# A change to a kernel

A Trainium2 kernel in raw Bass. Each change is traced through the code before it is run; then its result is given, and at the end why.

## The inputs

From the reference program:

~~~python
kernel_name = 'mk_conv_seq_d2_conv_nhwc512_r2_66afb5'
~~~

The reference program's inputs, by name, type and shape:

~~~text
x: float32 [2, 32, 32, 256]
L0_conv_gamma: float32 [256]
L0_conv_beta: float32 [256]
L0_conv_wq: float32 [256, 256]
L0_conv_bq: float32 [256]
L0_conv_wk: float32 [256, 256]
L0_conv_bk: float32 [256]
L0_conv_wv: float32 [256, 256]
L0_conv_bv: float32 [256]
L0_conv_wp: float32 [256, 256]
L0_conv_bp: float32 [256]
L1_conv_gn_gamma: float32 [256]
L1_conv_gn_beta: float32 [256]
L1_conv_wq: float32 [256, 256]
L1_conv_bq: float32 [256]
L1_conv_wk: float32 [256, 256]
L1_conv_bk: float32 [256]
L1_conv_wv: float32 [256, 256]
L1_conv_bv: float32 [256]
L1_conv_wo: float32 [256, 256]
L1_conv_bo: float32 [256]
~~~

## The kernel

This version passes the check below.

~~~python
from contextlib import ExitStack
import concourse.bass as bass
from concourse import mybir
F32 = mybir.dt.float32
F32R = mybir.dt.float32r
ALU = mybir.AluOpType
ACT = mybir.ActivationFunctionType
AX_X = mybir.AxisListType.X
P = 128
GROUPS = 32
EPS = (1e-5, 1e-6)
BANK = 512
VECTORS = ("gamma", "beta", "bq", "bk", "bv", "bp")
def two_attention_layers(nc, x, layers, vectors, out):
    IMAGES, N, C = x.shape
    LAYERS = len(layers)
    UNITS = IMAGES * LAYERS
    KC = C // P
    NB = N // P
    HALVES = N // BANK
    BPH = NB // HALVES
    PER_GROUP = C // GROUPS
    WX = C + 2
    SCALE = 1.0 / 16.0
    NV = len(VECTORS)
    TQ = KC * HALVES
    NR = NB // 2
    assert C == 256 and N == 1024 and IMAGES == 2 and LAYERS == 2
    x_rows = x.rearrange("b (p k) c -> b p k c", k=NB)
    bp_of_layers = vectors.rearrange("(l v) c -> v l c", v=NV)[VECTORS.index("bp"):VECTORS.index("bp") + 1, :, :]
    out_rows = out.rearrange("b (p k) c -> b p k c", k=NB)
    with ExitStack() as ctx:
        def sb(name, shape, dt=F32):
            return ctx.enter_context(nc.sbuf_tensor(name, shape, dt))
        def ps(name, shape):
            return ctx.enter_context(nc.psum_tensor(name, shape, F32))
        def sem(name):
            return ctx.enter_context(nc.semaphore(name))
        ident = sb("ident", [P, P])
        group_mean = sb("group_mean", [P, P])
        minus_half = sb("minus_half", [P, KC])
        xnat = sb("xnat", [P, IMAGES, NB, C])
        w_raw = {(l, k): sb(f"w_{k}{l}", [P, KC, C]) for l in range(LAYERS) for k in ("wq", "wk", "wv", "wp")}
        vec_rows = sb("vec_rows", [LAYERS * NV, C])
        vec_cols = sb("vec_cols", [P, KC, LAYERS * NV])
        bp_wide = sb("bp_wide", [P, LAYERS, C])
        wqT = sb("wqT", [P, LAYERS, KC, C])
        wkT_bk = sb("wkT_bk", [P, LAYERS, KC, C + 1])
        wvT = sb("wvT", [P, LAYERS, KC, C])
        A_hi = sb("A_hi", [P, LAYERS, KC, C], F32R)
        A_lo = sb("A_lo", [P, LAYERS, KC, C], F32R)
        Ac_hi = sb("Ac_hi", [P, KC, C], F32R)
        Ac_lo = sb("Ac_lo", [P, KC, C], F32R)
        Wx_hi = sb("Wx_hi", [P, LAYERS, KC, WX], F32R)
        Wx_lo = sb("Wx_lo", [P, LAYERS, KC, WX], F32R)
        U0, D0, NATT = 0, KC, KC + 1
        att_all = sb("att_all", [P, LAYERS, NATT])
        att = sb("att", [P, NATT])
        eps_all = sb("eps_all", [P, LAYERS])
        eps = sb("eps", [P, 1])
        gamma_beta = sb("gamma_beta", [P, KC, 2])
        out_bias = sb("out_bias", [P, LAYERS, C])
        xstat = sb("xstat", [P, NB, C])
        xraw = sb("xraw", [P, KC, N])
        xn = sb("xn", [P, KC, N])
        xn_hi = sb("xn_hi", [P, KC, N], F32R)
        xn_lo = sb("xn_lo", [P, KC, N], F32R)
        t_hi = sb("t_hi", [P, KC, N + P], F32R)
        t_lo = sb("t_lo", [P, KC, N + P], F32R)
        tb_hi = sb("tb_hi", [P, 2, KC, P], F32R)
        tb_lo = sb("tb_lo", [P, 2, KC, P], F32R)
        V = sb("V", [P, NB, 2 * C], F32R)
        w_row = sb("w_row", [P, NB])
        probs = sb("probs", [P, 2, N])
        pT_hi = sb("pT_hi", [P, 2, NB, P], F32R)
        pT_lo = sb("pT_lo", [P, 2, NB, P], F32R)
        neg_max = sb("neg_max", [P, 2])
        exp_bias = sb("exp_bias", [P, 2])
        row_sum = sb("row_sum", [P, NB])
        row_inv = sb("row_inv", [P, 2])
        part_out = sb("part_out", [P, 2, C])
        bn = sb("bn", [P, KC, NR, 6])
        mv = sb("mv", [P, KC, 2])
        gmean = sb("gmean", [P, KC])
        dev = sb("dev", [P, KC])
        dev2 = sb("dev2", [P, KC])
        var_c = sb("var_c", [P, KC])
        var_e = sb("var_e", [P, KC])
        r0 = sb("r0", [P, KC])
        r0sq = sb("r0sq", [P, KC])
        r_err = sb("r_err", [P, KC])
        rstd = sb("rstd", [P, KC])
        gain = sb("gain", [P, KC])
        gain_mean = sb("gain_mean", [P, KC])
        shift = sb("shift", [P, KC])
        S = [ps(f"S{i}", [P, N]) for i in range(2)]
        T0 = ps("T0", [P, BANK])
        T1 = ps("T1", [P, BANK])
        O = ps("O", [P, BANK])
        X = ps("X", [P, BANK])
        PT = [T0, T1]
        T_RING = [T0, T1, O, X]
        V_RING = [T0, T1, O]
        ld_x = [[sem(f"ld_x{b}_{r}") for r in range(NR)] for b in range(IMAGES)]
        ld_w = {(l, k): sem(f"ld_{k}{l}") for l in range(LAYERS) for k in ("wq", "wk", "wv", "wp")}
        ld_vec = sem("ld_vec")
        ld_bp = sem("ld_bp")
        stored = sem("stored")
        po_const = sem("po_const")
        po_block = sem("po_block")
        po_bk = sem("po_bk")
        po_norm = sem("po_norm")
        po_resid = sem("po_resid")
        po_unit = sem("po_unit")
        po_r0 = sem("po_r0")
        pe_vec = sem("pe_vec")
        pe_wT = sem("pe_wT")
        pe_A = sem("pe_A")
        pe_Wx = sem("pe_Wx")
        pe_small = sem("pe_small")
        pe_xT = sem("pe_xT")
        pe_gm = sem("pe_gm")
        pe_gv = sem("pe_gv")
        pe_t = sem("pe_t")
        pe_S = sem("pe_S")
        pe_V = sem("pe_V")
        pe_pT = sem("pe_pT")
        pe_O = sem("pe_O")
        ac_xstat = sem("ac_xstat")
        ac_wT = sem("ac_wT")
        ac_A = sem("ac_A")
        ac_Wx = sem("ac_Wx")
        ac_xT = sem("ac_xT")
        ac_t = sem("ac_t")
        ac_V = sem("ac_V")
        ac_P = sem("ac_P")
        ac_pT = sem("ac_pT")
        ac_xh = sem("ac_xh")
        dv_const = sem("dv_const")
        dv_vec = sem("dv_vec")
        dv_A = sem("dv_A")
        dv_Wx = sem("dv_Wx")
        dv_small = sem("dv_small")
        dv_bn = sem("dv_bn")
        dv_stat = sem("dv_stat")
        dv_t = sem("dv_t")
        dv_V = sem("dv_V")
        dv_max = sem("dv_max")
        dv_bias = sem("dv_bias")
        dv_pT = sem("dv_pT")
        dv_inv = sem("dv_inv")
        dv_part = sem("dv_part")
        dv_O = sem("dv_O")
        dv_xn = sem("dv_xn")
        dv_xl = sem("dv_xl")
        FIRST = 1
        AGGR, DEV, DEV2, VARC, VARE, R0SQ, RERR, RSTD, GAIN, GMUL, SHIFT = range(1, 12)
        STAT = SHIFT
        block = ctx.enter_context(nc.Block())
        @block.sync
        def _(sp):
            def load_image(b):
                for r in range(NR):
                    sp.dma_start(xnat[:, b, 2 * r:2 * r + 2, :], x_rows[b, :, 2 * r:2 * r + 2, :]).then_inc(ld_x[b][r], 16)
            def load_weights(l, names):
                for name in names:
                    sp.dma_start(w_raw[l, name][:], layers[l][name].rearrange("(k p) d -> p k d", p=P)
                                 ).then_inc(ld_w[l, name], 16)
            load_weights(0, ("wq", "wk"))
            load_image(0)
            load_weights(0, ("wv", "wp"))
            sp.dma_start(bp_wide[:], bp_of_layers.to_broadcast([P, LAYERS, C])).then_inc(ld_bp, 16)
            for l in range(1, LAYERS):
                load_weights(l, ("wq", "wk", "wv", "wp"))
            for b in range(1, IMAGES):
                load_image(b)
            with sp.Fori(0, IMAGES) as b:
                for i in range(NB):
                    sp.wait_ge(dv_O, FIRST + b * NB + (UNITS - IMAGES) * NB + i + 1)
                    sp.dma_start(out_rows[bass.ds(b, 1), :, i:i + 1, :], xnat[:, bass.ds(b, 1), i:i + 1, :]
                                 ).then_inc(stored, 16)
            sp.wait_ge(stored, 16 * IMAGES * NB)
        @block.gpsimd
        def _(pool):
            nc.gpsimd.memset(ident[:], 1.0).then_inc(po_const, 1)
            nc.gpsimd.memset(group_mean[:], 1.0 / PER_GROUP).then_inc(po_const, 1)
            pool.wait_ge(po_const, 2)
            nc.gpsimd.affine_select(out=ident[:], in_=ident[:], compare_op=ALU.is_equal, fill=0.0, base=0,
                                    pattern=[[-1, P]], channel_multiplier=1).then_inc(po_const, 1)
            gv = group_mean[:, :].rearrange("p (g j) -> p g j", j=PER_GROUP)
            nc.gpsimd.affine_select(out=gv, in_=gv, compare_op=ALU.is_ge, fill=0.0, base=0,
                                    pattern=[[-PER_GROUP, P // PER_GROUP], [0, PER_GROUP]],
                                    channel_multiplier=1).then_inc(po_const, 1)
            pool.wait_ge(po_const, 4)
            nc.gpsimd.affine_select(out=gv, in_=gv, compare_op=ALU.is_ge, fill=0.0, base=PER_GROUP - 1,
                                    pattern=[[PER_GROUP, P // PER_GROUP], [0, PER_GROUP]],
                                    channel_multiplier=-1).then_inc(po_const, 1)
            def layer_of(tile, l):
                return tile[:, bass.ds(l, 1)].rearrange("p a k c -> p (a k) c")
            def norm_parameters(l):
                nc.gpsimd.tensor_copy(eps[:], eps_all[:, bass.ds(l, 1)])
                nc.gpsimd.tensor_copy(gamma_beta[:], vec_cols[:, :, bass.ds(l * NV, 2)]).then_inc(po_norm, 1)
            def power(v):
                pool.wait_ge(dv_stat, v * STAT + VARE)
                nc.gpsimd.tensor_tensor(r0[:], var_e[:], minus_half[:], ALU.pow).then_inc(po_r0, 1)
            def unit_constants(l):
                nc.gpsimd.tensor_copy(att[:], att_all[:, bass.ds(l, 1), :].rearrange("p a n -> p (a n)"))
                nc.gpsimd.tensor_copy(Ac_hi[:], layer_of(A_hi, l)).then_inc(po_unit, 1)
                nc.gpsimd.tensor_copy(Ac_lo[:], layer_of(A_lo, l)).then_inc(po_unit, 1)
            pool.wait_ge(dv_const, 1)
            pool.wait_ge(dv_vec, 1)
            for l in range(LAYERS):
                nc.gpsimd.tensor_copy(wkT_bk[:, l, :, C], vec_cols[:, :, l * NV + VECTORS.index("bk")]).then_inc(po_bk, 1)
            norm_parameters(0)
            power(0)
            pool.wait_ge(ac_A, KC)
            nc.gpsimd.tensor_copy(A_hi[:, 0], Ac_hi[:])
            pool.wait_ge(dv_A, KC)
            nc.gpsimd.tensor_copy(A_lo[:, 0], Ac_lo[:]).then_inc(po_unit, 1)
            pool.wait_ge(dv_small, 1)
            nc.gpsimd.tensor_copy(att[:], att_all[:, 0, :]).then_inc(po_unit, 1)
            pool.wait_ge(pe_xT, NR)
            pool.wait_ge(dv_small, LAYERS)
            pool.wait_ge(dv_A, LAYERS * KC)
            def t_block(u, i, parity):
                for src, dst in ((t_hi, tb_hi), (t_lo, tb_lo)):
                    nc.gpsimd.tensor_copy(dst[:, parity], src[:, :, bass.ds(i * P, P)]).then_inc(po_block, 1)
            def residual(u, i):
                rows = xnat[:, bass.ds(u % IMAGES, 1), bass.ds(i, 1), :].rearrange("p a b c -> p (a b) c")
                nc.gpsimd.tensor_tensor(rows, rows, out_bias[:, bass.ds(u // IMAGES, 1), :], ALU.add).then_inc(po_resid, 1)
            def unit(u, last):
                if not last:
                    norm_parameters((u + 1) // IMAGES)
                pool.wait_ge(dv_t, u * TQ + TQ)
                pool.wait_ge(dv_O, FIRST + u * NB)
                residual(u, 0)
                t_block(u, 2, 0)
                residual(u, 1)
                if not last:
                    power(u + 1)
                with pool.Fori(0, NB // 2 - 1) as j:
                    for k in range(2):
                        i = 2 * j + k
                        pool.wait_ge(pe_S, u * NB + i + 2)
                        t_block(u, i + 3, 1 - k)
                        residual(u, i + 2)
                if not last:
                    pool.wait_ge(dv_V, u * NB + NB)
                    unit_constants((u + 1) // IMAGES)
            with pool.Fori(0, UNITS - 1) as u:
                unit(u, False)
            unit(UNITS - 1, True)
        @block.scalar
        def _(act):
            act.dma_start(vec_rows[:], vectors).then_inc(ld_vec, 16)
            def raw_rows(v, r, bank):
                act.wait_ge(pe_xT, v * NR + r + 1)
                nc.scalar.copy(xraw[:, :, 2 * r * P:2 * (r + 1) * P], bank.rearrange("p (k n) -> p k n", k=KC)
                               ).then_inc(ac_xT, 1)
            def weight_transposed(l, n):
                bank, dst = ((T0, wqT[:, l]), (T1, wkT_bk[:, l, :, 0:C]), (O, wvT[:, l]))[n]
                act.wait_ge(pe_wT, 3 * l + n + 1)
                nc.scalar.copy(dst, bank[:, :].rearrange("p (k c) -> p k c", k=KC)).then_inc(ac_wT, 1)
            def A_high(l, k):
                act.wait_ge(pe_A, KC * l + k + 1)
                nc.scalar.activation((A_hi[:, l] if l else Ac_hi)[:, k, :], S[0][:, k * BANK:k * BANK + C],
                                     ACT.Identity, scale=SCALE)
                nc.scalar.activation(Wx_hi[:, l, k, C:C + 1], S[0][:, k * BANK + C:k * BANK + C + 1],
                                     ACT.Identity, scale=SCALE).then_inc(ac_A, 1)
            def Wx_high(l):
                for k in range(KC):
                    act.wait_ge(pe_Wx, KC * l + k + 1)
                    nc.scalar.copy(Wx_hi[:, l, k, 0:C], S[1][:, k * BANK:k * BANK + C]).then_inc(ac_Wx, 1)
            def xn_high(v, pieces=range(TQ)):
                for q in pieces:
                    h, k = divmod(q, KC)
                    act.wait_ge(dv_xn, v * TQ + q + 1)
                    cols = slice(h * BANK, (h + 1) * BANK)
                    nc.scalar.copy(xn_hi[:, k, cols], xn[:, k, cols]).then_inc(ac_xh, 1)
            weight_transposed(0, 0)
            weight_transposed(0, 1)
            for r in range(NR):
                raw_rows(0, r, S[1][:, (r % 2) * BANK:(r % 2 + 1) * BANK])
                if r == 1:
                    A_high(0, 0)
            A_high(0, 1)
            weight_transposed(0, 2)
            weight_transposed(1, 0)
            weight_transposed(1, 1)
            Wx_high(0)
            weight_transposed(1, 2)
            xn_high(0)
            A_high(1, 0)
            A_high(1, 1)
            Wx_high(1)
            for r in range(NR):
                act.wait_ge(ld_x[1][r], 16)
            def v_high(u, m):
                act.wait_ge(pe_V, u * NB + m + 1)
                nc.scalar.copy(V[:, m, 0:C], V_RING[m % 3][:, 0:C]).then_inc(ac_V, 1)
            def exponentials(u, i, parity):
                act.wait_ge(dv_bias, u * NB + i + 1)
                nc.scalar.activation(probs[:, parity, :], S[parity][:], ACT.Exp, bias=exp_bias[:, parity:parity + 1],
                                     accum_out=row_sum[:, bass.ds(i, 1)]).then_inc(ac_P, 1)
            def p_high(u, i, parity):
                for h in range(HALVES):
                    act.wait_ge(pe_pT, (u * NB + i) * HALVES + h + 1)
                    nc.scalar.copy(pT_hi[:, parity, h * BPH:(h + 1) * BPH, :],
                                   PT[h][:, :].rearrange("p (m n) -> p m n", m=BPH)).then_inc(ac_pT, 1)
            def unit(u, last):
                if not last:
                    act.wait_ge(dv_O, FIRST + u * NB)
                for q in range(TQ):
                    if not last:
                        nc.scalar.copy(xstat[:, 2 * q:2 * q + 2, :], xnat[:, bass.ds((u + 1) % IMAGES, 1), 2 * q:2 * q + 2, :]
                                       .rearrange("p a b c -> p (a b) c")).then_inc(ac_xstat, 1)
                    h, k = divmod(q, KC)
                    act.wait_ge(pe_t, u * TQ + q + 1)
                    nc.scalar.activation(t_hi[:, k, h * BANK:(h + 1) * BANK], T_RING[q][:], ACT.Identity,
                                         bias=att[:, U0 + k:U0 + k + 1]).then_inc(ac_t, 1)
                for m in range(NB):
                    v_high(u, m)
                    if not last and m % 2 == 0:
                        raw_rows(u + 1, m // 2, X[:])
                    if m == 4:
                        exponentials(u, 0, 0)
                p_high(u, 0, 0)
                exponentials(u, 1, 1)
                with act.Fori(0, NB // 2 - 1) as j:
                    for k in range(2):
                        i = 2 * j + k
                        p_high(u, i + 1, 1 - k)
                        exponentials(u, i + 2, k)
                p_high(u, NB - 1, 1)
                if not last:
                    xn_high(u + 1)
            with act.Fori(0, UNITS - 1) as u:
                unit(u, False)
            unit(UNITS - 1, True)
        @block.vector
        def _(dve):
            nc.vector.memset(minus_half[:], -0.5)
            for t in (t_hi, t_lo):
                nc.vector.memset(t[:, :, N:].bitcast(F32), 0.0)
            for l in range(LAYERS):
                nc.vector.memset(eps_all[:, l:l + 1], EPS[l])
                for wx in (Wx_hi, Wx_lo):
                    last = nc.vector.memset(wx[:, l, :, C + 1:WX].bitcast(F32), 0.0)
            last.then_inc(dv_const, 1)
            dve.wait_ge(dv_const, 1)
            def statistics_of(v, r):
                dve.wait_ge(ac_xT, v * NR + r + 1)
                for k in range(KC):
                    last = nc.vector.bn_stats(bn[:, k, r, :], xraw[:, k, 2 * r * P:2 * (r + 1) * P])
                last.then_inc(dv_bn, 1)
            def A_low(l, k):
                hi, lo = (A_hi[:, l], A_lo[:, l]) if l else (Ac_hi, Ac_lo)
                dve.wait_ge(ac_A, KC * l + k + 1)
                nc.vector.scalar_tensor_tensor(lo[:, k, :], S[0][:, k * BANK:k * BANK + C], SCALE,
                                               hi[:, k, :].bitcast(F32), ALU.mult, ALU.subtract)
                nc.vector.scalar_tensor_tensor(Wx_lo[:, l, k, C:C + 1], S[0][:, k * BANK + C:k * BANK + C + 1], SCALE,
                                               Wx_hi[:, l, k, C:C + 1].bitcast(F32), ALU.mult, ALU.subtract
                                               ).then_inc(dv_A, 1)
            def Wx_low(l, k):
                dve.wait_ge(ac_Wx, KC * l + k + 1)
                nc.vector.tensor_tensor(Wx_lo[:, l, k, 0:C], S[1][:, k * BANK:k * BANK + C],
                                        Wx_hi[:, l, k, 0:C].bitcast(F32), ALU.subtract).then_inc(dv_Wx, 1)
            def biases(l, bank):
                dve.wait_ge(pe_small, l + 1)
                nc.vector.tensor_scalar(att_all[:, l, :], bank[:, C:C + NATT], SCALE, None, ALU.mult)
                nc.vector.tensor_tensor(out_bias[:, l, :], bank[:, 0:C], bp_wide[:, l, :], ALU.add).then_inc(dv_small, 1)
            def group_statistics(v):
                at = v * STAT
                for k in range(KC):
                    last = nc.vector.bn_aggr(mv[:, k, :], bn[:, k, :, :].rearrange("p b s -> p (b s)"))
                last.then_inc(dv_stat, 1)
                dve.wait_ge(pe_gm, v + 1)
                nc.vector.tensor_copy(gmean[:], X[:, 0:KC])
                dve.wait_ge(dv_stat, at + AGGR)
                nc.vector.tensor_tensor(dev[:], mv[:, :, 0], X[:, 0:KC], ALU.subtract).then_inc(dv_stat, 1)
                dve.wait_ge(dv_stat, at + DEV)
                nc.vector.tensor_tensor(dev2[:], dev[:], dev[:], ALU.mult).then_inc(dv_stat, 1)
                dve.wait_ge(dv_stat, at + DEV2)
                nc.vector.tensor_tensor(var_c[:], dev2[:], mv[:, :, 1], ALU.add).then_inc(dv_stat, 1)
            def variance(v):
                dve.wait_ge(pe_gv, v + 1)
                dve.wait_ge(po_norm, v + 1)
                nc.vector.tensor_scalar(var_e[:], X[:, 0:KC], eps[:], None, ALU.add).then_inc(dv_stat, 1)
            def affine_map(v):
                at = v * STAT
                dve.wait_ge(po_r0, v + 1)
                nc.vector.tensor_tensor(r0sq[:], r0[:], r0[:], ALU.mult).then_inc(dv_stat, 1)
                dve.wait_ge(dv_stat, at + R0SQ)
                nc.vector.scalar_tensor_tensor(r_err[:], r0sq[:], -0.5, var_e[:], ALU.mult, ALU.mult).then_inc(dv_stat, 1)
                dve.wait_ge(dv_stat, at + RERR)
                nc.vector.scalar_tensor_tensor(rstd[:], r_err[:], 1.5, r0[:], ALU.add, ALU.mult).then_inc(dv_stat, 1)
                dve.wait_ge(dv_stat, at + RSTD)
                nc.vector.tensor_tensor(gain[:], rstd[:], gamma_beta[:, :, 0], ALU.mult).then_inc(dv_stat, 1)
                dve.wait_ge(dv_stat, at + GAIN)
                nc.vector.tensor_tensor(gain_mean[:], gain[:], gmean[:], ALU.mult).then_inc(dv_stat, 1)
                dve.wait_ge(dv_stat, at + GMUL)
                nc.vector.tensor_tensor(shift[:], gamma_beta[:, :, 1], gain_mean[:], ALU.subtract).then_inc(dv_stat, 1)
            def normalise(v):
                dve.wait_ge(dv_stat, v * STAT + SHIFT)
                for h in range(HALVES):
                    normalise_half(h)
            def normalise_half(h):
                for k in range(KC):
                    cols = slice(h * BANK, (h + 1) * BANK)
                    nc.vector.tensor_scalar(xn[:, k, cols], xraw[:, k, cols], gain[:, k:k + 1], shift[:, k:k + 1],
                                            ALU.mult, ALU.add).then_inc(dv_xn, 1)
            def xn_low(v, h):
                for k in range(KC):
                    dve.wait_ge(ac_xh, v * TQ + h * KC + k + 1)
                    cols = slice(h * BANK, (h + 1) * BANK)
                    nc.vector.tensor_tensor(xn_lo[:, k, cols], xn[:, k, cols], xn_hi[:, k, cols].bitcast(F32),
                                            ALU.subtract).then_inc(dv_xl, 1)
            dve.wait_ge(pe_vec, 1)
            nc.vector.tensor_copy(vec_cols[:], O[:, 0:KC * LAYERS * NV].rearrange("p (k r) -> p k r", k=KC)
                                  ).then_inc(dv_vec, 1)
            statistics_of(0, 0)
            statistics_of(0, 1)
            A_low(0, 0)
            statistics_of(0, 2)
            statistics_of(0, 3)
            dve.wait_ge(dv_bn, NR)
            A_low(0, 1)
            group_statistics(0)
            variance(0)
            Wx_low(0, 0)
            affine_map(0)
            Wx_low(0, 1)
            dve.wait_ge(dv_stat, SHIFT)
            normalise_half(0)
            normalise_half(1)
            dve.wait_ge(ld_bp, 16)
            biases(0, X)
            xn_low(0, 0)
            xn_low(0, 1)
            biases(1, O)
            for k in range(KC):
                A_low(1, k)
            for k in range(KC):
                Wx_low(1, k)
            dve.wait_ge(dv_small, LAYERS)
            dve.wait_ge(dv_Wx, LAYERS * KC)
            nc.vector.memset(w_row[:], 0.0).then_inc(dv_O, FIRST)
            def v_low(u, m):
                bank = V_RING[m % 3]
                dve.wait_ge(ac_V, u * NB + m + 1)
                nc.vector.tensor_tensor(V[:, m, C:2 * C], bank[:, 0:C], V[:, m, 0:C].bitcast(F32), ALU.subtract)
                nc.vector.tensor_scalar(w_row[:, m:m + 1], bank[:, C:C + 1], att[:, D0:D0 + 1], None, ALU.add
                                        ).then_inc(dv_V, 1)
            def row_max(u, i, parity):
                dve.wait_ge(pe_S, u * NB + i + 1)
                nc.vector.tensor_reduce(neg_max[:, parity:parity + 1], S[parity][:], AX_X, ALU.max, negate=True
                                        ).then_inc(dv_max, 1)
            def bias_of(u, i, parity, first=False):
                dve.wait_ge(dv_V, u * NB + (i + 1 if first else NB))
                dve.wait_ge(dv_max, u * NB + i + 1)
                w = w_row[:, bass.ds(i, 1)]
                nc.vector.scalar_tensor_tensor(exp_bias[:, parity:parity + 1], neg_max[:, parity:parity + 1], w, w,
                                               ALU.subtract, ALU.add).then_inc(dv_bias, 1)
            def p_low(u, i, parity):
                for h in range(HALVES):
                    dve.wait_ge(ac_pT, (u * NB + i) * HALVES + h + 1)
                    nc.vector.tensor_tensor(pT_lo[:, parity, h * BPH:(h + 1) * BPH, :],
                                            PT[h][:, :].rearrange("p (m n) -> p m n", m=BPH),
                                            pT_hi[:, parity, h * BPH:(h + 1) * BPH, :].bitcast(F32),
                                            ALU.subtract).then_inc(dv_pT, 1)
            def output(u, i, parity, bank):
                nc.vector.reciprocal(row_inv[:, parity:parity + 1], row_sum[:, bass.ds(i, 1)]).then_inc(dv_inv, 1)
                dve.wait_ge(dv_inv, u * NB + i + 1)
                dve.wait_ge(pe_O, u * NB + i + 1)
                dve.wait_ge(po_resid, u * NB + i + 1)
                rows = xnat[:, bass.ds(u % IMAGES, 1), bass.ds(i, 1), :].rearrange("p a b c -> p (a b c)")
                inv = row_inv[:, parity:parity + 1]
                nc.vector.scalar_tensor_tensor(part_out[:, parity, :], bank[:, C:2 * C], inv, rows,
                                               ALU.mult, ALU.add).then_inc(dv_part, 1)
                dve.wait_ge(dv_part, u * NB + i + 1)
                nc.vector.scalar_tensor_tensor(rows, bank[:, 0:C], inv, part_out[:, parity, :],
                                               ALU.mult, ALU.add).then_inc(dv_O, 1)
            def unit(u, last):
                for q in range(TQ):
                    h, k = divmod(q, KC)
                    dve.wait_ge(ac_t, u * TQ + q + 1)
                    cols = slice(h * BANK, (h + 1) * BANK)
                    nc.vector.scalar_tensor_tensor(t_lo[:, k, cols], T_RING[q][:], att[:, U0 + k:U0 + k + 1],
                                                   t_hi[:, k, cols].bitcast(F32), ALU.add, ALU.subtract
                                                   ).then_inc(dv_t, 1)
                row_max(u, 0, 0)
                for m in range(NB):
                    if not last and m == NB - 1:
                        dve.wait_ge(dv_bn, (u + 1) * NR + NR)
                    v_low(u, m)
                    if m == 0:
                        bias_of(u, 0, 0, first=True)
                    if not last and m % 2 == 0:
                        statistics_of(u + 1, m // 2)
                if not last:
                    group_statistics(u + 1)
                row_max(u, 1, 1)
                bias_of(u, 1, 1, first=True)
                if not last:
                    variance(u + 1)
                p_low(u, 0, 0)
                if not last:
                    affine_map(u + 1)
                    normalise(u + 1)
                with dve.Fori(0, NB // 2 - 1) as j:
                    for k in range(2):
                        i = 2 * j + k
                        row_max(u, i + 2, k)
                        bias_of(u, i + 2, k)
                        p_low(u, i + 1, 1 - k)
                        output(u, i, k, O)
                p_low(u, NB - 1, 1)
                if not last:
                    xn_low(u + 1, 0)
                output(u, NB - 2, 0, X)
                if not last:
                    xn_low(u + 1, 1)
                output(u, NB - 1, 1, O)
            with dve.Fori(0, UNITS - 1) as u:
                unit(u, False)
            unit(UNITS - 1, True)
        @block.tensor
        def _(pe):
            def passes(bank, pairs, start=True):
                todo = [(lo_s, hi_m) for (_, lo_s), (hi_m, _) in pairs]
                todo += [p for (hi_s, _), (hi_m, lo_m) in pairs for p in ((hi_s, lo_m), (hi_s, hi_m))]
                for n, (stationary, moving) in enumerate(todo):
                    last = nc.tensor.matmul(bank, stationary, moving, start=(n == 0), stop=(n == len(todo) - 1))
                return last
            def transpose_weight(l, n):
                name, bank = (("wq", T0), ("wk", T1), ("wv", O))[n]
                pe.wait_ge(ld_w[l, name], 16)
                if l:
                    pe.wait_ge(ac_wT, n + 1)
                for kd in range(KC):
                    for kc in range(KC):
                        last = nc.tensor.transpose(bank[:, kd * C + kc * P:kd * C + (kc + 1) * P],
                                                   w_raw[l, name][:, kc, kd * P:(kd + 1) * P], ident[:])
                last.then_inc(pe_wT, 1)
            def A_product(l, mc):
                pe.wait_ge(ac_wT, 3 * l + 2)
                pe.wait_ge(po_bk, l + 1)
                if l:
                    pe.wait_ge(dv_A, mc + 1)
                for kd in range(KC):
                    last = nc.tensor.matmul(S[0][:, mc * BANK:mc * BANK + C + 1], wqT[:, l, kd, mc * P:(mc + 1) * P],
                                            wkT_bk[:, l, kd, :], start=(kd == 0), stop=(kd == KC - 1))
                last.then_inc(pe_A, 1)
            def Wx_product(l, mc):
                pe.wait_ge(ac_wT, 3 * l + 3)
                pe.wait_ge(ld_w[l, "wp"], 16)
                if l:
                    pe.wait_ge(dv_Wx, mc + 1)
                else:
                    pe.wait_ge(ac_xT, NR - KC + mc + 1)
                for kd in range(KC):
                    last = nc.tensor.matmul(S[1][:, mc * BANK:mc * BANK + C], wvT[:, l, kd, mc * P:(mc + 1) * P],
                                            w_raw[l, "wp"][:, kd, :], start=(kd == 0), stop=(kd == KC - 1))
                last.then_inc(pe_Wx, 1)
            def biases(l, bank):
                pe.wait_ge(ld_w[l, "wp"], 16)
                def wide(name, kd):
                    r = l * NV + VECTORS.index(name)
                    return vec_cols[:, kd, r:r + 1].to_broadcast([P, P])
                for kd in range(KC):
                    nc.tensor.matmul(bank[:, 0:C], wide("bv", kd), w_raw[l, "wp"][:, kd, :], start=(kd == 0), stop=(kd == KC - 1))
                for mc in range(KC):
                    for kd in range(KC):
                        r = l * NV + VECTORS.index("bq")
                        nc.tensor.matmul(bank[:, C + mc:C + mc + 1], wkT_bk[:, l, kd, mc * P:(mc + 1) * P],
                                         vec_cols[:, kd, r:r + 1], start=(kd == 0), stop=(kd == KC - 1))
                for kd in range(KC):
                    r = l * NV + VECTORS.index("bk")
                    last = nc.tensor.matmul(bank[:, C + D0:C + D0 + 1], wide("bq", kd), vec_cols[:, kd, r:r + 1],
                                            start=(kd == 0), stop=(kd == KC - 1))
                last.then_inc(pe_small, 1)
            def transpose_rows(bank, rows, r):
                for k in range(KC):
                    for i in range(2):
                        last = nc.tensor.transpose(bank[:, (2 * k + i) * P:(2 * k + i + 1) * P],
                                                   rows[:, 2 * r + i, k * P:(k + 1) * P], ident[:])
                last.then_inc(pe_xT, 1)
            def mean_of_groups(v):
                pe.wait_ge(ac_xT, v * NR + NR)
                pe.wait_ge(dv_stat, v * STAT + AGGR)
                nc.tensor.matmul(X[:, 0:KC], group_mean[:], mv[:, :, 0], start=True, stop=True).then_inc(pe_gm, 1)
            def variance_of_groups(v):
                pe.wait_ge(dv_stat, v * STAT + VARC)
                nc.tensor.matmul(X[:, 0:KC], group_mean[:], var_c[:], start=True, stop=True).then_inc(pe_gv, 1)
            pe.wait_ge(po_const, 5)
            transpose_weight(0, 0)
            pe.wait_ge(ld_vec, 16)
            for k in range(KC):
                last = nc.tensor.transpose(O[:, k * LAYERS * NV:(k + 1) * LAYERS * NV],
                                           vec_rows[:, k * P:(k + 1) * P], ident[0:LAYERS * NV, 0:LAYERS * NV])
            last.then_inc(pe_vec, 1)
            transpose_weight(0, 1)
            for r in range(NR):
                pe.wait_ge(ld_x[0][r], 16)
                if r >= 2:
                    pe.wait_ge(ac_xT, r - 1)
                transpose_rows(S[1][:, (r % 2) * BANK:(r % 2 + 1) * BANK], xnat[:, 0], r)
                if r == 1:
                    A_product(0, 0)
            A_product(0, 1)
            pe.wait_ge(dv_vec, 1)
            transpose_weight(0, 2)
            transpose_weight(1, 0)
            transpose_weight(1, 1)
            mean_of_groups(0)
            Wx_product(0, 0)
            variance_of_groups(0)
            Wx_product(0, 1)
            transpose_weight(1, 2)
            pe.wait_ge(dv_stat, VARE)
            biases(0, X)
            pe.wait_ge(ac_wT, 6)
            biases(1, O)
            for mc in range(KC):
                A_product(1, mc)
            for mc in range(KC):
                Wx_product(1, mc)
            def t_product(u):
                pe.wait_ge(po_unit, u * 2 + 2)
                for q in range(TQ):
                    h, k = divmod(q, KC)
                    cols = slice(h * BANK, (h + 1) * BANK)
                    if k == 0:
                        pe.wait_ge(dv_xl, u * TQ + (h + 1) * KC)
                    if q == 2:
                        pe.wait_ge(dv_O, FIRST + u * NB)
                    passes(T_RING[q][:], [((Ac_hi[:, kc, k * P:(k + 1) * P], Ac_lo[:, kc, k * P:(k + 1) * P]),
                                           (xn_hi[:, kc, cols], xn_lo[:, kc, cols])) for kc in range(KC)]
                           ).then_inc(pe_t, 1)
            def scores(u, i, parity, first=False):
                if first:
                    pe.wait_ge(dv_t, u * TQ + KC)
                    t_block = [t[:, :, i * P:(i + 1) * P] for t in (t_hi, t_lo)]
                else:
                    pe.wait_ge(po_block, (u * (NB - 1) + i - 2) * 2 + 2)
                    pe.wait_ge(ac_P, u * NB + i - 1)
                    t_block = [tb[:, parity] for tb in (tb_hi, tb_lo)]
                todo = []
                for kc in range(KC):
                    todo.append((t_block[1][:, kc, :], xn_hi, kc))
                    todo.append((t_block[0][:, kc, :], xn_lo, kc))
                    todo.append((t_block[0][:, kc, :], xn_hi, kc))
                for n, (stationary, moving, kc) in enumerate(todo):
                    for h in range(HALVES):
                        last = nc.tensor.matmul(S[parity][:, h * BANK:(h + 1) * BANK], stationary,
                                                moving[:, kc, h * BANK:(h + 1) * BANK],
                                                start=(n == 0), stop=(n == len(todo) - 1))
                last.then_inc(pe_S, 1)
            def values(u, m):
                if m < 3:
                    pe.wait_ge(dv_t, u * TQ + m + 1)
                else:
                    pe.wait_ge(dv_V, u * NB + m - 2)
                rows = slice(m * P, (m + 1) * P)
                l = bass.ds(u // IMAGES, 1)
                passes(V_RING[m % 3][:, 0:WX], [((xn_hi[:, kc, rows], xn_lo[:, kc, rows]),
                                                 (Wx_hi[:, l, kc, :].rearrange("p a c -> p (a c)"),
                                                  Wx_lo[:, l, kc, :].rearrange("p a c -> p (a c)")))
                                                for kc in range(KC)]).then_inc(pe_V, 1)
            def next_rows(u, r):
                pe.wait_ge(ac_xstat, u * NR + r + 1)
                if r == 0:
                    pe.wait_ge(dv_t, u * TQ + TQ)
                else:
                    pe.wait_ge(ac_xT, (u + 1) * NR + r)
                transpose_rows(X, xstat, r)
            def transpose_probs(u, i, parity, first=False):
                pe.wait_ge(ac_P, u * NB + i + 1)
                if first:
                    pe.wait_ge(dv_V, u * NB + NB)
                else:
                    pe.wait_ge(dv_pT, (u * NB + i) * HALVES)
                for h in range(HALVES):
                    for m in range(BPH):
                        at = (h * BPH + m) * P
                        last = nc.tensor.transpose(PT[h][:, m * P:(m + 1) * P], probs[:, parity, at:at + P], ident[:])
                    last.then_inc(pe_pT, 1)
            def attend(u, i, parity, bank):
                pe.wait_ge(dv_pT, (u * NB + i) * HALVES + HALVES)
                for m in range(NB):
                    nc.tensor.matmul(bank[:], pT_hi[:, parity, m, :], V[:, m, :], start=(m == 0), stop=False)
                    last = nc.tensor.matmul(bank[:, C:2 * C], pT_lo[:, parity, m, :], V[:, m, 0:C],
                                            start=False, stop=(m == NB - 1))
                last.then_inc(pe_O, 1)
            def unit(u, last):
                t_product(u)
                scores(u, 0, 0, first=True)
                for m in range(NB):
                    values(u, m)
                    if not last and m % 2 == 0:
                        next_rows(u, m // 2)
                scores(u, 1, 1, first=True)
                if not last:
                    mean_of_groups(u + 1)
                transpose_probs(u, 0, 0, first=True)
                if not last:
                    variance_of_groups(u + 1)
                with pe.Fori(0, NB // 2 - 1) as j:
                    for k in range(2):
                        i = 2 * j + k
                        scores(u, i + 2, k)
                        transpose_probs(u, i + 1, 1 - k)
                        pe.wait_ge(dv_O, FIRST + u * NB + i)
                        attend(u, i, k, O)
                transpose_probs(u, NB - 1, 1)
                if not last:
                    pe.wait_ge(dv_stat, (u + 1) * STAT + VARE)
                attend(u, NB - 2, 0, X)
                pe.wait_ge(dv_O, FIRST + u * NB + NB - 2)
                attend(u, NB - 1, 1, O)
            with pe.Fori(0, UNITS - 1) as u:
                unit(u, False)
            unit(UNITS - 1, True)
_L0 = {"gamma": "L0_conv_gamma", "beta": "L0_conv_beta", "wq": "L0_conv_wq", "bq": "L0_conv_bq", "wk": "L0_conv_wk",
       "bk": "L0_conv_bk", "wv": "L0_conv_wv", "bv": "L0_conv_bv", "wp": "L0_conv_wp", "bp": "L0_conv_bp"}
_L1 = {"gamma": "L1_conv_gn_gamma", "beta": "L1_conv_gn_beta", "wq": "L1_conv_wq", "bq": "L1_conv_bq",
       "wk": "L1_conv_wk", "bk": "L1_conv_bk", "wv": "L1_conv_wv", "bv": "L1_conv_bv", "wp": "L1_conv_wo",
       "bp": "L1_conv_bo"}
def kernel(**inputs):
    import numpy as _np
    import concourse.bacc as _bacc
    from concourse import mybir as _mybir
    from concourse.bass_utils import run_bass_kernel_spmd as _run
    nc = _bacc.Bacc("TRN2", target_bir_lowering=False, num_devices=1)
    arrays = {}
    def dram(name, a):
        a = _np.ascontiguousarray(a)
        arrays[f"in_{name}"] = a
        return nc.dram_tensor(f"in_{name}", a.shape, _mybir.dt.from_np(a.dtype), kind="ExternalInput").ap()
    x = dram("x", inputs["x"])
    layers = [{k: dram(names[k], inputs[names[k]]) for k in ("wq", "wk", "wv", "wp")} for names in (_L0, _L1)]
    vectors = dram("vectors", _np.stack([inputs[names[k]] for names in (_L0, _L1) for k in VECTORS]))
    out = nc.dram_tensor("out_0", inputs["x"].shape, _mybir.dt.float32, kind="ExternalOutput").ap()
    two_attention_layers(nc, x.rearrange("b h w c -> b (h w) c"), layers, vectors,
                         out.rearrange("b h w c -> b (h w) c"))
    r = _run(nc, [arrays], core_ids=[0])
    return r.results[0]["out_0"]
~~~

## The check

Each version is built for the chip and then run in the instruction-level simulator with its race detector on. The run must end, and the outputs must be finite and agree with the reference within bounds. A version can fail by a data race, a semaphore race, a deadlock, NaN or inf, wrong values, a read of memory that it has not written, or a refusal by the build. The simulator fills memory that was never written with NaN and refuses most reads of bytes that still belong to an earlier tile.

## Change 1, to the kernel above

~~~diff
--- before.py
+++ after.py
@@ -10,7 +10,8 @@
 GROUPS = 32
 EPS = (1e-5, 1e-6)
 BANK = 512
-VECTORS = ("gamma", "beta", "bq", "bk", "bv", "bp")
+VECTORS = ("gamma", "beta", "bv", "bq", "bk", "bp")
+WIDE = VECTORS[3:]
 def two_attention_layers(nc, x, layers, vectors, out):
     IMAGES, N, C = x.shape
     LAYERS = len(layers)
@@ -27,7 +28,7 @@
     NR = NB // 2
     assert C == 256 and N == 1024 and IMAGES == 2 and LAYERS == 2
     x_rows = x.rearrange("b (p k) c -> b p k c", k=NB)
-    bp_of_layers = vectors.rearrange("(l v) c -> v l c", v=NV)[VECTORS.index("bp"):VECTORS.index("bp") + 1, :, :]
+    vectors_of_layer = vectors.rearrange("(a l v) c -> a l v c", a=1, v=NV)
     out_rows = out.rearrange("b (p k) c -> b p k c", k=NB)
     with ExitStack() as ctx:
         def sb(name, shape, dt=F32):
@@ -43,7 +44,7 @@
         w_raw = {(l, k): sb(f"w_{k}{l}", [P, KC, C]) for l in range(LAYERS) for k in ("wq", "wk", "wv", "wp")}
         vec_rows = sb("vec_rows", [LAYERS * NV, C])
         vec_cols = sb("vec_cols", [P, KC, LAYERS * NV])
-        bp_wide = sb("bp_wide", [P, LAYERS, C])
+        wide = sb("wide", [P, LAYERS, len(WIDE), C])
         wqT = sb("wqT", [P, LAYERS, KC, C])
         wkT_bk = sb("wkT_bk", [P, LAYERS, KC, C + 1])
         wvT = sb("wvT", [P, LAYERS, KC, C])
@@ -55,6 +56,7 @@
         Wx_lo = sb("Wx_lo", [P, LAYERS, KC, WX], F32R)
         U0, D0, NATT = 0, KC, KC + 1
         att_all = sb("att_all", [P, LAYERS, NATT])
+        products = sb("products", [P, LAYERS, NATT, C])
         att = sb("att", [P, NATT])
         eps_all = sb("eps_all", [P, LAYERS])
         eps = sb("eps", [P, 1])
@@ -104,7 +106,7 @@
         ld_x = [[sem(f"ld_x{b}_{r}") for r in range(NR)] for b in range(IMAGES)]
         ld_w = {(l, k): sem(f"ld_{k}{l}") for l in range(LAYERS) for k in ("wq", "wk", "wv", "wp")}
         ld_vec = sem("ld_vec")
-        ld_bp = sem("ld_bp")
+        ld_wide = [sem(f"ld_wide{l}") for l in range(LAYERS)]
         stored = sem("stored")
         po_const = sem("po_const")
         po_block = sem("po_block")
@@ -117,7 +119,7 @@
         pe_wT = sem("pe_wT")
         pe_A = sem("pe_A")
         pe_Wx = sem("pe_Wx")
-        pe_small = sem("pe_small")
+        pe_ob = sem("pe_ob")
         pe_xT = sem("pe_xT")
         pe_gm = sem("pe_gm")
         pe_gv = sem("pe_gv")
@@ -140,7 +142,8 @@
         dv_vec = sem("dv_vec")
         dv_A = sem("dv_A")
         dv_Wx = sem("dv_Wx")
-        dv_small = sem("dv_small")
+        dv_ob = sem("dv_ob")
+        dv_att = sem("dv_att")
         dv_bn = sem("dv_bn")
         dv_stat = sem("dv_stat")
         dv_t = sem("dv_t")
@@ -166,12 +169,17 @@
                 for name in names:
                     sp.dma_start(w_raw[l, name][:], layers[l][name].rearrange("(k p) d -> p k d", p=P)
                                  ).then_inc(ld_w[l, name], 16)
+            def load_wide(l):
+                at = VECTORS.index(WIDE[0])
+                sp.dma_start(wide[:, l], vectors_of_layer[:, l, at:at + len(WIDE), :].to_broadcast([P, len(WIDE), C])
+                             ).then_inc(ld_wide[l], 16)
             load_weights(0, ("wq", "wk"))
             load_image(0)
             load_weights(0, ("wv", "wp"))
-            sp.dma_start(bp_wide[:], bp_of_layers.to_broadcast([P, LAYERS, C])).then_inc(ld_bp, 16)
-            for l in range(1, LAYERS):
-                load_weights(l, ("wq", "wk", "wv", "wp"))
+            load_weights(1, ("wq", "wk"))
+            load_wide(0)
+            load_weights(1, ("wv", "wp"))
+            load_wide(1)
             for b in range(1, IMAGES):
                 load_image(b)
             with sp.Fori(0, IMAGES) as b:
@@ -217,10 +225,10 @@
             nc.gpsimd.tensor_copy(A_hi[:, 0], Ac_hi[:])
             pool.wait_ge(dv_A, KC)
             nc.gpsimd.tensor_copy(A_lo[:, 0], Ac_lo[:]).then_inc(po_unit, 1)
-            pool.wait_ge(dv_small, 1)
+            pool.wait_ge(dv_att, 1)
             nc.gpsimd.tensor_copy(att[:], att_all[:, 0, :]).then_inc(po_unit, 1)
             pool.wait_ge(pe_xT, NR)
-            pool.wait_ge(dv_small, LAYERS)
+            pool.wait_ge(dv_ob, LAYERS)
             pool.wait_ge(dv_A, LAYERS * KC)
             def t_block(u, i, parity):
                 for src, dst in ((t_hi, tb_hi), (t_lo, tb_lo)):
@@ -365,10 +373,19 @@
                 dve.wait_ge(ac_Wx, KC * l + k + 1)
                 nc.vector.tensor_tensor(Wx_lo[:, l, k, 0:C], S[1][:, k * BANK:k * BANK + C],
                                         Wx_hi[:, l, k, 0:C].bitcast(F32), ALU.subtract).then_inc(dv_Wx, 1)
-            def biases(l, bank):
-                dve.wait_ge(pe_small, l + 1)
-                nc.vector.tensor_scalar(att_all[:, l, :], bank[:, C:C + NATT], SCALE, None, ALU.mult)
-                nc.vector.tensor_tensor(out_bias[:, l, :], bank[:, 0:C], bp_wide[:, l, :], ALU.add).then_inc(dv_small, 1)
+            def attention_vectors(l):
+                bq, bk = (wide[:, l, WIDE.index(n), :] for n in ("bq", "bk"))
+                dve.wait_ge(ld_wide[l], 16)
+                for k in range(KC):
+                    nc.vector.tensor_tensor_reduce(out=products[:, l, U0 + k, :], in0=w_raw[l, "wk"][:, k, :], in1=bq,
+                                                   scale=SCALE, scalar=0.0, op0=ALU.mult, op1=ALU.add, accum_out=att_all[:, l, U0 + k:U0 + k + 1])
+                nc.vector.tensor_tensor_reduce(out=products[:, l, D0, :], in0=bk, in1=bq, scale=SCALE, scalar=0.0,
+                                               op0=ALU.mult, op1=ALU.add, accum_out=att_all[:, l, D0:D0 + 1]
+                                               ).then_inc(dv_att, 1)
+            def output_bias(l, bank):
+                dve.wait_ge(pe_ob, l + 1)
+                nc.vector.tensor_tensor(out_bias[:, l, :], bank[:, 0:C], wide[:, l, WIDE.index("bp"), :], ALU.add
+                                        ).then_inc(dv_ob, 1)
             def group_statistics(v):
                 at = v * STAT
                 for k in range(KC):
@@ -432,17 +449,18 @@
             Wx_low(0, 1)
             dve.wait_ge(dv_stat, SHIFT)
             normalise_half(0)
+            attention_vectors(0)
+            xn_low(0, 0)
             normalise_half(1)
-            dve.wait_ge(ld_bp, 16)
-            biases(0, X)
-            xn_low(0, 0)
+            output_bias(0, X)
             xn_low(0, 1)
-            biases(1, O)
-            for k in range(KC):
-                A_low(1, k)
-            for k in range(KC):
-                Wx_low(1, k)
-            dve.wait_ge(dv_small, LAYERS)
+            A_low(1, 0)
+            A_low(1, 1)
+            attention_vectors(1)
+            output_bias(1, O)
+            Wx_low(1, 0)
+            Wx_low(1, 1)
+            dve.wait_ge(dv_ob, LAYERS)
             dve.wait_ge(dv_Wx, LAYERS * KC)
             nc.vector.memset(w_row[:], 0.0).then_inc(dv_O, FIRST)
             def v_low(u, m):
@@ -562,23 +580,13 @@
                     last = nc.tensor.matmul(S[1][:, mc * BANK:mc * BANK + C], wvT[:, l, kd, mc * P:(mc + 1) * P],
                                             w_raw[l, "wp"][:, kd, :], start=(kd == 0), stop=(kd == KC - 1))
                 last.then_inc(pe_Wx, 1)
-            def biases(l, bank):
+            def output_bias(l, bank):
                 pe.wait_ge(ld_w[l, "wp"], 16)
-                def wide(name, kd):
-                    r = l * NV + VECTORS.index(name)
-                    return vec_cols[:, kd, r:r + 1].to_broadcast([P, P])
+                r = l * NV + VECTORS.index("bv")
                 for kd in range(KC):
-                    nc.tensor.matmul(bank[:, 0:C], wide("bv", kd), w_raw[l, "wp"][:, kd, :], start=(kd == 0), stop=(kd == KC - 1))
-                for mc in range(KC):
-                    for kd in range(KC):
-                        r = l * NV + VECTORS.index("bq")
-                        nc.tensor.matmul(bank[:, C + mc:C + mc + 1], wkT_bk[:, l, kd, mc * P:(mc + 1) * P],
-                                         vec_cols[:, kd, r:r + 1], start=(kd == 0), stop=(kd == KC - 1))
-                for kd in range(KC):
-                    r = l * NV + VECTORS.index("bk")
-                    last = nc.tensor.matmul(bank[:, C + D0:C + D0 + 1], wide("bq", kd), vec_cols[:, kd, r:r + 1],
-                                            start=(kd == 0), stop=(kd == KC - 1))
-                last.then_inc(pe_small, 1)
+                    last = nc.tensor.matmul(bank[:, 0:C], vec_cols[:, kd, r:r + 1].to_broadcast([P, P]),
+                                            w_raw[l, "wp"][:, kd, :], start=(kd == 0), stop=(kd == KC - 1))
+                last.then_inc(pe_ob, 1)
             def transpose_rows(bank, rows, r):
                 for k in range(KC):
                     for i in range(2):
@@ -618,9 +626,9 @@
             Wx_product(0, 1)
             transpose_weight(1, 2)
             pe.wait_ge(dv_stat, VARE)
-            biases(0, X)
+            output_bias(0, X)
             pe.wait_ge(ac_wT, 6)
-            biases(1, O)
+            output_bias(1, O)
             for mc in range(KC):
                 A_product(1, mc)
             for mc in range(KC):
~~~

### Trace

1. Hunks in order.
- `VECTORS` becomes gamma, beta, bv, bq, bk, bp. `WIDE = VECTORS[3:]` is (bq, bk, bp).
- `bp_of_layers` gives way to `vectors_of_layer`, a DRAM view [1, 2, 6, 256].
- `bp_wide` becomes `wide` [P, 2, 3, 256]. `products` [P, 2, 3, 256] is new.
- `ld_bp` becomes two `ld_wide`; `pe_small` becomes `pe_ob`; `dv_small` becomes `dv_ob` plus `dv_att`.
- Sync adds `load_wide` and interleaves it with layer 1's weights.
- Pool waits on `dv_att` for `att`, then on `dv_ob`.
- Vector: `biases` splits into `attention_vectors` (three `tensor_tensor_reduce`) and `output_bias`; the prologue is reordered.
- Tensor: `biases` shrinks to the bv product in columns 0:256 of X and O.

2. Row order of the vectors. The host stacks by `VECTORS`, so layer l has rows 6l..6l+5. `norm_parameters` takes columns `l * NV` and the next, still gamma and beta. The bk column in `wkT_bk` and the bv column on Tensor use `VECTORS.index`, so they follow the new order. Here `at` = 3, so rows 3:6 are bq, bk, bp, matching `WIDE.index` 0, 1, 2. No index is stale.

3. The broadcast load. `vectors_of_layer[:, l, at:at + len(WIDE), :]` is [1, 3, 256], broadcast to [128, 3, 256]; the destination `wide[:, l]` has the same shape. The source repeats with step 0 and the destination names each element once. The Trainium skill's DMA page allows a repeating source. Each of the two DMAs has its own semaphore and is waited at 16, so no partial count is shared.

4. Space, in bytes per partition. `ident`, `group_mean` and `minus_half` take 1032; `xnat` 16384; the eight `w_raw` 16384; vector rows and columns 1120; `wide` 6144; `wqT`, `wkT_bk`, `wvT` 12304; A 8192; Ac 4096; Wx 8256; `products` 6144; `out_bias` 2048; `xstat`, `xraw` and the three `xn` tensors 40960; t 18432; tb 4096; V 16384; `probs` 8192; pT 16384; `part_out` 2048; the rest under 1000. The total is near 189 thousand, about 185 KiB, against roughly 208 usable. PSUM is unchanged. Semaphores grow by two.

5. The new Vector operands. `in0=w_raw[l, "wk"][:, k, :]` and `in1=bq` are both fp32 SBUF [128, 256] starting at partition 0, so the quadrant hazard does not arise. The output is [128, 256] and the accumulator [128, 1]. Two tensor inputs with an accumulator is a form the Vector page describes. The Trainium skill does not state the builder's keyword list for this operation; nothing printed contradicts the one used.

6. Are the values the same? Formerly column C+mc was the product of `wkT_bk[:, l, kd, mc*P:...]`, element (p, c) = wk[c, 128kd+p], with bq: sum over d of wk[c, d] bq[d]. Now `w_raw` at (p, k, d) holds wk[128k+p, d], and the row sum against bq gives the same number for channel 128k+p in column k. Column `D0` was the sum of bq·bk on every partition; now bk and bq are broadcast rows summed on each partition. SCALE, 1/16, was applied once by `tensor_scalar`; it is applied once by `scale=SCALE`, and with an additive reduction it matters not whether before or after the sum. The initial value is 0.0. The accumulators are fp32.

7. Who orders the `wk` load before the Vector read? `attention_vectors` waits only `ld_wide[l]`. For l = 0, Vector has passed `A_low(0, 0)`, which waits `ac_A` 1. Scalar reached that after `pe_A` 1, and Tensor issued that product after waiting `ld_w[0, "wk"]` in `transpose_weight(0, 1)`. The chain covers the DMA. For l = 1 the call follows `A_low(1, 1)`, which waits `ac_A` 4, hence `pe_A` 4, which lies behind `transpose_weight(1, 1)` and its wait on `ld_w[1, "wk"]`. Where the layer-1 call stands it is closed.

8. Who orders `wide` before `output_bias`? For l = 0, `attention_vectors(0)` precedes it on Vector and waited `ld_wide[0]` at 16. For l = 1, `attention_vectors(1)` stands just before. Both halves are written before they are read.

9. Readers of `att_all`. Pool waits `dv_att` 1, raised by the third reduction of layer 0, and copies `att_all[:, 0, :]`. The first two reductions precede it on Vector's queue, which is strict FIFO, and write different columns. For layer 1 Pool does not wait `dv_att` 2, but waits `dv_ob` 2, raised by `output_bias(1, O)`, queued behind all of layer 1's reductions. The first layer-1 copy is far later still, behind `dv_V` counts. `unit_constants` therefore reads finished values. Both increments of `dv_att` are on Vector's reductions, which complete in queue order, so the second cannot meet the wait before the first.

10. Do the three reductions disturb one another? `products[:, l, U0 + k]` and `products[:, l, D0]` are slots 0, 1, 2 of each layer, each written once and never read. No same-engine read-after-write arises, since Vector does not read `att_all`.

11. PSUM X. Tensor waits `dv_stat` VARE (5) before `output_bias(0, X)`, after Vector's `var_e` read. Vector reads X after `pe_ob` 1. The next write to X is t product q = 3; at q = 2 Tensor waits `dv_O` 1, raised after Vector's wait on `dv_ob` 2. Ordered.

12. PSUM O. The bank held layer 1's `wv` transpose; `pe.wait_ge(ac_wT, 6)` still precedes `output_bias(1, O)`. Vector reads after `pe_ob` 2. The next write is q = 2, behind the same `dv_O` wait. Each group writes only columns 0:256 with start on kd = 0, so no second group opens in the bank.

13. Do the removed matmuls take away a needed wait? They read `wkT_bk` and `vec_cols`; the remaining one needs `vec_cols`, covered by `pe.wait_ge(dv_vec, 1)`. The `wp` wait remains in `output_bias`.

14. Deadlock through the Vector order. `normalise_half(0)` raises `dv_xn` to 2; `xn_low(0, 0)` needs `ac_xh` 2. Scalar's `xn_high(0)` copies pieces 0 and 1 on `dv_xn` 1 and 2, then blocks for 3, which comes from `normalise_half(1)` after `xn_low(0, 0)`. Before `xn_high`, Scalar needs `pe_wT` 6; Tensor reaches that after `variance_of_groups(0)` and `Wx_product(0, 1)`, whose Vector counts were already given. No cycle.

15. The rest of the prologue. `output_bias(0, X)` needs `pe_ob` 1, which needs `dv_stat` 5, given. `A_low(1, 0)` needs `ac_A` 3: Tensor passes `output_bias(1, O)` on `ac_wT` 6 without Vector, and `A_product(1, 0)` needs `dv_A` 1, given. `A_product(1, 1)` needs `dv_A` 2, also given. Thus `A_low(1, 1)` clears, then `attention_vectors(1)` waits only for a DMA on a queue that Sync issues without blocking. `Wx_product(1, mc)` needs `dv_Wx` 1 and 2, given earlier. It closes.

16. An early start of `t_product(0)`. Its first two pieces need `po_unit` 2 and `dv_xl` 2. T0 and T1 were last read by Scalar under `ac_wT` 4 and 5, and Tensor has already waited 6. Scalar's unit 0 is held by `dv_O` 1. The main loop's counts are untouched, with `dv_xl` still 4 per unit.

17. Weighing. No fault was found. The riskiest new access is the Vector read of `w_raw[1, "wk"]` without its own load wait; `A_low(1, 1)`'s wait on `ac_A` closes it. What remains is the builder's acceptance of the new reduction instruction. The forecast is a pass.

Verdict before the run: it passes the check (chance of passing: 85 in 100).

### Result

The version passed the check.

## Why change 1 passed

A near version failed with a semaphore race:

~~~text
SemaphoreRace: DVE (I-842) waits for semaphore $117 ld_wide >= 16, which can be met by SP (I-62) (incremented it to 16) and also by SP (I-65) (incremented it to 32): on hardware the wait may pass after either.
~~~

From that version to this one:

~~~diff
--- before.py
+++ after.py
@@ -46,5 +46,4 @@
         vec_cols = sb("vec_cols", [P, KC, LAYERS * NV])
         wide = sb("wide", [P, LAYERS, len(WIDE), C])
-        product = sb("product", [P, C])
         wqT = sb("wqT", [P, LAYERS, KC, C])
         wkT_bk = sb("wkT_bk", [P, LAYERS, KC, C + 1])
@@ -58,4 +57,5 @@
         U0, D0, NATT = 0, KC, KC + 1
         att_all = sb("att_all", [P, LAYERS, NATT])
+        products = sb("products", [P, LAYERS, NATT, C])
         att = sb("att", [P, NATT])
         eps_all = sb("eps_all", [P, LAYERS])
@@ -107,5 +107,5 @@
         ld_w = {(l, k): sem(f"ld_{k}{l}") for l in range(LAYERS) for k in ("wq", "wk", "wv", "wp")}
         ld_vec = sem("ld_vec")
-        ld_wide = sem("ld_wide")
+        ld_wide = [sem(f"ld_wide{l}") for l in range(LAYERS)]
         stored = sem("stored")
         po_const = sem("po_const")
@@ -173,5 +173,5 @@
                 at = VECTORS.index(WIDE[0])
                 sp.dma_start(wide[:, l], vectors_of_layer[:, l, at:at + len(WIDE), :].to_broadcast([P, len(WIDE), C])
-                             ).then_inc(ld_wide, 16)
+                             ).then_inc(ld_wide[l], 16)
             load_weights(0, ("wq", "wk"))
             load_image(0)
@@ -376,9 +376,9 @@
             def attention_vectors(l):
                 bq, bk = (wide[:, l, WIDE.index(n), :] for n in ("bq", "bk"))
-                dve.wait_ge(ld_wide, 16 * (l + 1))
+                dve.wait_ge(ld_wide[l], 16)
                 for k in range(KC):
-                    nc.vector.tensor_tensor_reduce(out=product[:], in0=w_raw[l, "wk"][:, k, :], in1=bq, scale=SCALE, scalar=0.0,
-                                                   op0=ALU.mult, op1=ALU.add, accum_out=att_all[:, l, U0 + k:U0 + k + 1])
-                nc.vector.tensor_tensor_reduce(out=product[:], in0=bk, in1=bq, scale=SCALE, scalar=0.0,
+                    nc.vector.tensor_tensor_reduce(out=products[:, l, U0 + k, :], in0=w_raw[l, "wk"][:, k, :], in1=bq,
+                                                   scale=SCALE, scalar=0.0, op0=ALU.mult, op1=ALU.add, accum_out=att_all[:, l, U0 + k:U0 + k + 1])
+                nc.vector.tensor_tensor_reduce(out=products[:, l, D0, :], in0=bk, in1=bq, scale=SCALE, scalar=0.0,
                                                op0=ALU.mult, op1=ALU.add, accum_out=att_all[:, l, D0:D0 + 1]
                                                ).then_inc(dv_att, 1)
@@ -457,7 +457,7 @@
             A_low(1, 0)
             A_low(1, 1)
+            attention_vectors(1)
             output_bias(1, O)
             Wx_low(1, 0)
-            attention_vectors(1)
             Wx_low(1, 1)
             dve.wait_ge(dv_ob, LAYERS)
~~~

The change adds two broadcast loads from one queue, for layers 0 and 1, and Vector must read `wide[:, l]` only after that layer's load has landed. That is where the near version broke. `ld_wide = [sem(f"ld_wide{l}") for l in range(LAYERS)]` with `.then_inc(ld_wide[l], 16)` and `dve.wait_ge(ld_wide[l], 16)` keeps it right: each semaphore has one DMA and one threshold, 16.

The near version used a single `ld_wide`: both loads added 16 to it and Vector waited for `16 * (l + 1)`. Nothing held back the second load until the layer 0 wait had passed or the first load had landed. The message names that wait: `>= 16` can be met by SP (I-62), which took it to 16, and by SP (I-65), which took it to 32. Those are the two `load_wide` DMAs, the only instructions that increment `ld_wide`.

The deciding rule is in the message, and the Trainium skill's DMA page agrees: two DMAs in flight on one semaphore can fill a count before the first has fully landed. It asks for one semaphore per in-flight slot. Vector could then read `bq` and `bk` of layer 0 too early; that outcome was not run.

On a chip. No chip run of this version is shown, and a pass in the simulator leaves that open.

The trace in hindsight. The forecast was right. Step 3 decided it: "Each of the two DMAs has its own semaphore and is waited at 16, so no partial count is shared." The near run shows what sharing costs, though step 17 ranked the `w_raw[1, "wk"]` read as riskier.

Step 5 says "Two tensor inputs with an accumulator is a form the Vector page describes". The page describes an accumulator output in general, as an instruction followed by an accumulator read. That step rested partly on a guess about the builder's keywords.

The result settles that doubt about `tensor_tensor_reduce`, and in the simulator the ordering of steps 7 to 9. The space total, about 189 thousand bytes, recounts correctly.

To carry over. When a change adds several DMAs that can be in flight together, check that every increment a wait does not count is ordered after that wait or after the increments it counts. A running count on one shared semaphore, short of the total of all its loads, does not, without that order, show which load landed, even from a single issuing queue.
